# A change to a kernel

A Trainium2 kernel in raw Bass. Each change is traced through the code before it is run; then its result is given, and at the end why.

## The reference

~~~python
import numpy as np
import jax
import jax.numpy as jnp
def _softmax(x, axis=-1):
    return jax.nn.softmax(x, axis=axis)
def _gelu(x):
    return jax.nn.gelu(x, approximate=True)
def _silu(x):
    return jax.nn.silu(x)
def _sigmoid(x):
    return jax.nn.sigmoid(x)
def _layernorm(x, axis=-1, eps=1e-05):
    m = jnp.mean(x, axis=axis, keepdims=True)
    v = jnp.var(x, axis=axis, keepdims=True)
    return (x - m) / jnp.sqrt(v + eps)
def _scatter_add(tgt, idx, src, axis=0):
    return tgt.at[idx].add(src)
def _segment_sum(src, seg, n):
    return jax.ops.segment_sum(src, seg, n)
kernel_name = 'mk_prb_d1_jaxref_r4_2dd148'
def setup_inputs(seed: int=0):
    np.random.seed(seed)
    _w = jnp.asarray
    def _L0_attn_setup():
        import jax, jax.numpy as jnp
        import numpy as np
        import math
        N_HEAD = 16
        N_EMBD = 256
        HEAD_D = N_EMBD // N_HEAD
        BASE = 2500
        def rope(Y):
            d = Y.shape[-1]
            t = Y.shape[-2]
            theta = BASE ** (-2.0 * jnp.arange(d // 2, dtype=Y.dtype) / d)
            theta2 = jnp.concatenate([theta, theta], axis=0)
            pos = jnp.arange(1, t + 1, dtype=Y.dtype)
            C = pos[:, None] * theta2[None, :]
            cos, sin = (jnp.cos(C), jnp.sin(C))
            Y2 = jnp.concatenate([-Y[..., d // 2:], Y[..., :d // 2]], axis=-1)
            return Y * cos + Y2 * sin
        key = jax.random.key(seed)
        ks = jax.random.split(key, 9)
        s = 0.02
        x = jax.random.normal(ks[0], (4, 512, N_EMBD), dtype=jnp.float32)
        Wq = jax.random.normal(ks[1], (N_EMBD, N_EMBD), dtype=jnp.float32) * s
        bq = jnp.zeros((N_EMBD,), dtype=jnp.float32)
        Wk = jax.random.normal(ks[2], (N_EMBD, N_EMBD), dtype=jnp.float32) * s
        bk = jnp.zeros((N_EMBD,), dtype=jnp.float32)
        Wv = jax.random.normal(ks[3], (N_EMBD, N_EMBD), dtype=jnp.float32) * s
        bv = jnp.zeros((N_EMBD,), dtype=jnp.float32)
        Wo = jax.random.normal(ks[4], (N_EMBD, N_EMBD), dtype=jnp.float32) * s
        bo = jnp.zeros((N_EMBD,), dtype=jnp.float32)
        return {'x': x, 'Wq': Wq, 'bq': bq, 'Wk': Wk, 'bk': bk, 'Wv': Wv, 'bv': bv, 'Wo': Wo, 'bo': bo}
    _L0_attn_in = _L0_attn_setup()
    def _L0_ffn_setup():
        import jax, jax.numpy as jnp
        import numpy as np
        IN_F, OUT_F, BLOCK, NBLK = (256, 1024, 64, 16)
        TOPK = NBLK // 4
        key = jax.random.key(seed)
        ks = jax.random.split(key, 7)
        s = 1.0 / np.sqrt(IN_F)
        s2 = 1.0 / np.sqrt(OUT_F)
        return {'x': jax.random.normal(ks[0], (4, 1024, IN_F), jnp.float32), 'router_w': jax.random.uniform(ks[1], (NBLK, IN_F), jnp.float32, -s, s), 'router_b': jax.random.uniform(ks[2], (NBLK,), jnp.float32, -s, s), 'w1': jax.random.uniform(ks[3], (OUT_F, IN_F), jnp.float32, -s, s), 'b1': jax.random.uniform(ks[4], (OUT_F,), jnp.float32, -s, s), 'w2': jax.random.uniform(ks[5], (IN_F, OUT_F), jnp.float32, -s2, s2), 'b2': jax.random.uniform(ks[6], (IN_F,), jnp.float32, -s2, s2)}
    _L0_ffn_in = _L0_ffn_setup()
    _d = {'L0_attn_x': _L0_attn_in['x'], 'L0_attn_Wq': _L0_attn_in['Wq'], 'L0_attn_bq': _L0_attn_in['bq'], 'L0_attn_Wk': _L0_attn_in['Wk'], 'L0_attn_bk': _L0_attn_in['bk'], 'L0_attn_Wv': _L0_attn_in['Wv'], 'L0_attn_bv': _L0_attn_in['bv'], 'L0_attn_Wo': _L0_attn_in['Wo'], 'L0_attn_bo': _L0_attn_in['bo'], 'L0_ffn_router_w': _L0_ffn_in['router_w'], 'L0_ffn_router_b': _L0_ffn_in['router_b'], 'L0_ffn_w1': _L0_ffn_in['w1'], 'L0_ffn_b1': _L0_ffn_in['b1'], 'L0_ffn_w2': _L0_ffn_in['w2'], 'L0_ffn_b2': _L0_ffn_in['b2']}
    _x0 = _d['L0_attn_x']
    _d['L0_attn_x'] = jax.random.normal(jax.random.fold_in(jax.random.key(seed), 1), (4, 1024, 256), dtype=_x0.dtype)
    del _x0
    return _d
def reference(L0_attn_x, L0_attn_Wq, L0_attn_bq, L0_attn_Wk, L0_attn_bk, L0_attn_Wv, L0_attn_bv, L0_attn_Wo, L0_attn_bo, L0_ffn_router_w, L0_ffn_router_b, L0_ffn_w1, L0_ffn_b1, L0_ffn_w2, L0_ffn_b2):
    def _L0_attn_ref(x, Wq, bq, Wk, bk, Wv, bv, Wo, bo):
        import jax, jax.numpy as jnp
        import numpy as np
        import math
        N_HEAD = 16
        N_EMBD = 256
        HEAD_D = N_EMBD // N_HEAD
        BASE = 2500
        def rope(Y):
            d = Y.shape[-1]
            t = Y.shape[-2]
            theta = BASE ** (-2.0 * jnp.arange(d // 2, dtype=Y.dtype) / d)
            theta2 = jnp.concatenate([theta, theta], axis=0)
            pos = jnp.arange(1, t + 1, dtype=Y.dtype)
            C = pos[:, None] * theta2[None, :]
            cos, sin = (jnp.cos(C), jnp.sin(C))
            Y2 = jnp.concatenate([-Y[..., d // 2:], Y[..., :d // 2]], axis=-1)
            return Y * cos + Y2 * sin
        b, t, _ = x.shape
        def split_heads(y):
            return y.reshape(b, t, N_HEAD, HEAD_D).transpose(0, 2, 1, 3)
        q = split_heads(x @ Wq.T + bq)
        k = split_heads(x @ Wk.T + bk)
        v = split_heads(x @ Wv.T + bv)
        q, k = (rope(q), rope(k))
        scale = math.sqrt(HEAD_D)
        att = jnp.einsum('bhqd,bhkd->bhqk', q, k) / scale
        mask = jnp.tril(jnp.ones((t, t), dtype=bool))
        att = jnp.where(mask, att, -jnp.inf)
        att = jax.nn.softmax(att, axis=-1)
        y = jnp.einsum('bhqk,bhkd->bhqd', att, v)
        y = y.transpose(0, 2, 1, 3).reshape(b, t, N_EMBD)
        return y @ Wo.T + bo
    def _L0_ffn_ref(x, router_w, router_b, w1, b1, w2, b2):
        import jax, jax.numpy as jnp
        import numpy as np
        IN_F, OUT_F, BLOCK, NBLK = (256, 1024, 64, 16)
        TOPK = NBLK // 4
        x_shape = x.shape
        xf = x.reshape(-1, IN_F)
        n = xf.shape[0]
        prob = jax.nn.softmax(xf @ router_w.T + router_b, axis=-1)
        _, idx = jax.lax.top_k(prob, TOPK)
        mask = jnp.zeros((n, NBLK), bool).at[jnp.arange(n)[:, None], idx].set(True)
        w1b = w1.reshape(NBLK, BLOCK, IN_F)
        b1b = b1.reshape(NBLK, BLOCK)
        h = jnp.einsum('nd,ibd->nib', xf, w1b) + b1b
        h = jnp.where(mask[:, :, None], h, jnp.zeros((), h.dtype))
        h = jax.nn.relu(h)
        w2b = w2.reshape(IN_F, NBLK, BLOCK)
        y = jnp.einsum('nib,dib->nd', jnp.where(mask[:, :, None], h, 0.0), w2b) + b2
        return y.reshape(x_shape)
    x = L0_attn_x
    xn = _layernorm(x, axis=-1)
    x = x + _L0_attn_ref(xn, L0_attn_Wq, L0_attn_bq, L0_attn_Wk, L0_attn_bk, L0_attn_Wv, L0_attn_bv, L0_attn_Wo, L0_attn_bo) + _L0_ffn_ref(xn, L0_ffn_router_w, L0_ffn_router_b, L0_ffn_w1, L0_ffn_b1, L0_ffn_w2, L0_ffn_b2)
    return x
_drawn_inputs = setup_inputs
def setup_inputs(seed=0):
    import zlib
    import numpy as np
    out = dict(_drawn_inputs(seed))
    spreads = {'L0_attn_bq': (0.0, 0.8),
     'L0_attn_bk': (0.0, 0.8),
     'L0_attn_bv': (0.0, 0.291),
     'L0_attn_bo': (0.0, 0.1)}
    factors = {'L0_attn_Wq': 8.0,
     'L0_attn_Wk': 8.0,
     'L0_attn_Wv': 6.371,
     'L0_ffn_b1': 8.0,
     'L0_ffn_b2': 3.084}
    for name, (base, spread) in spreads.items():
        noise = np.random.default_rng([zlib.crc32(name.encode()), seed]).standard_normal(out[name].shape)
        drawn = base * np.exp(spread * noise) if base else spread * noise
        out[name] = jnp.asarray(drawn.astype(out[name].dtype))
    for name, factor in factors.items():
        out[name] = (out[name] * factor).astype(out[name].dtype)
    return out
~~~

## The kernel

This version passes the check below. Parts that the changes do not touch are left out, as marked.

~~~python
from contextlib import ExitStack
import numpy as np
import concourse.bass as bass
from concourse import mybir
F32 = mybir.dt.float32
BF16 = mybir.dt.bfloat16
I32 = mybir.dt.int32
ALU = mybir.AluOpType
ACT = mybir.ActivationFunctionType
AX = mybir.AxisListType
P = 128
B, T, D = 4, 1024, 256
H, HD = 16, 16
F, NBLK, TOPK = 1024, 16, 4
NT = T // P
KB = D // P
FB = F // P
GH = 4
NG = H // GH
GROUPS = B * NG
HALF = 512
QTR = 256
VW = HD + 1
OW = 32
NTERM = 6
NPIECE = 3
KROWS = NTERM * HD
SROWS = KROWS + NPIECE
# ... lines 29 to 31 left out
LOWEST = -3e38
EPS = 1e-5
SCALE = 1.0 / float(HD) ** 0.5
RSQRT_MAGIC = float(0x5F3759DF)
NEWTON = 3
LN_CHAIN = 3 + 3 * NEWTON
LN_STEPS = 2 * NT + LN_CHAIN
WARM = 18
UNITS = [(c, j) for c in range(2) for j in range(NT) if j * P < (c + 1) * HALF]
NU = len(UNITS)
# ... lines 42 to 44 left out
BANKS, P_COLS, STACKS = 7, 2304, 3
# ... lines 46 to 51 left out
PIECES_INC = 16 * 2 * NTERM
def chain(b, r):
    return b * 4 + r - 1
def diagonal(c, j):
    return j * P >= c * HALF
# ... lines 57 to 68 left out
COST = {"hid": 2 * 4 * QTR + QTR, "ffn": FB // 2 * 4 * D, "proj": KB * 4 * HALF, "v": KB * 4 * (D + NBLK),
# ... lines 70 to 79 left out
def group_work(b, g):
    more = b + 1 < B
# ... lines 82 to 126 left out
def width(k):
    c, j = UNITS[k]
    return (c + 1) * HALF - max(c * HALF, j * P)
def regions():
    owner, at, over = [-4 * NU] * (P_COLS // P), [], []
# ... lines 132 to 138 left out
    return at, over
PROBS_AT, PROBS_OVER = regions()
READ = {"ffn": 810, "maxT": 500, "unselT": 1500, "out": 1450, "outl": 800, "bo": 900,
        "hid": 830, "xnT": 1140, "proj": 1380, "v": 830}
# ... lines 143 to 148 stand in the diff
    clock, free, user, reader = 0, [0] * BANKS, [None] * BANKS, [None] * BANKS
    ready = {"scalar": 0, "vector": 0}
    maxima = [("max", n, j) for n in range(GROUPS) for j in range(NU * GH)]
# ... lines 152 to 157 stand in the diff
        engine = engine_of(kind)
        held = sum(reader[i] == engine and free[i] > clock for i in range(BANKS))
        return min(free) <= clock and held < MOST
    def fill(what, columns):
        nonlocal clock
        at = min(range(BANKS), key=lambda i: free[i])
        clock = max(clock, free[at]) + columns
        if user[at] is not None:
            before[what] = user[at]
        bank[what], user[at], reader[at] = at, what, engine_of(what[0])
        return at
    def read(what, at, columns):
        engine = engine_of(what[0])
        ready[engine] = max(ready[engine], clock + LATE) + columns
        free[at] = ready[engine] + FREED
    def do_max():
        nonlocal maxed, wide
        what = maxima[maxed]
        i, c, w = MAXU[what[2] // GH]
        order.append(what)
        wide = w > P
# ... lines 179 to 192 stand in the diff
    def do_norm():
        chore = next(chore for chore in chores if chore[2][0] == "norm")
# ... lines 195 to 205 stand in the diff
            clock += 4 * width(u % NU)
        summed = stop
        if stop % NU in (0, 4):
            chores.append((clock, scored + 8, ("norm", (stop - 1) // NU, 0 if stop % NU else 1)))
    def do_work(works):
        nonlocal clock, wide
        what = works.pop(0)
        order.append(what)
        wide = what[0] != "maxT"
        if what[0] == "ffn":
            at = fill(what[:3], COST["ffn"])
            free[at] = clock + 4000
            if begun and maxed < len(maxima) and may_fill("max"):
                do_max()
            order.append(works.pop(0))
            clock += COST["ffn"]
# ... lines 222 to 227 stand in the diff
            chores.append((ready["scalar"] + FREED, scored + 5, ("route", what[1])))
            chores.append((ready["scalar"] + FREED, scored + 9, ("found", what[1])))
        return COST[what[0]]
    def chore_ready():
        able = [chore for chore in chores if chore[0] <= clock]
        return able and (ready["vector"] <= clock or any(due <= scored for _, due, _ in able))
    def do_chore():
        nonlocal values_free
        able = [chore for chore in chores if chore[0] <= clock]
        late = [chore for chore in able if chore[1] <= scored]
        chore = (late or able)[0]
        if chore[2][0] in ("stats", "variance", "guess", "newton", "route", "found"):
            chore = next(other for other in chores if (other[2][0] in ("route", "found")) == (chore[2][0] in ("route", "found"))
                         and other[2][0] not in ("norm", "turn"))
        chores.remove(chore)
        what = chore[2]
        order.append(what)
        ready["vector"] = max(ready["vector"], clock)
# ... lines 246 to 251 stand in the diff
    def do_turn():
        work = to_turn.pop(0)
        do_work([("maxT",) + work[1:]])
        turned.append(work[1:])
# ... lines 256 to 259 left out
    def score_ready(n, k):
        if k in (0, 4) and ((n, k // 4) not in turned or placed[n * NU * GH + (48 if k else 16)] > clock):
            return False
        return may_fill("score")
    first = list(FIRST)
# ... lines 265 to 272 stand in the diff
            do_max()
        elif works:
            do_work(works)
        else:
            clock += 50
    for n in range(GROUPS):
# ... lines 279 to 283 left out
        total, done = sum(COST[what[0]] for what in works + [what for _, what in later]), 0
        for i in range(NU * GH):
            k, h = i // GH, i % GH
            while later and later[0][0] <= k:
                works.append(later.pop(0)[1])
            while True:
                stop = run_end()
                share = total * (i + 1) / (NU * GH)
# ... lines 292 to 302 stand in the diff
                        do_max()
                    done += do_work(works)
                elif max_ready():
                    do_max()
                elif score_ready(n, k):
# ... lines 308 to 313 left out
        while works:
            do_work(works)
    for what in LAST:
        if what == "run":
            do_run()
        elif what == "norm":
# ... lines 320 to 328 stand in the diff
           or what[0] == "max"]
# ... lines 330 to 336 stand in the diff
        def sem(name):
            return ctx.enter_context(nc.semaphore(name))
        banks = ctx.enter_context(nc.psum_tensor("banks", [P, BANKS, HALF], F32))
        o_bank = ctx.enter_context(nc.psum_tensor("o_bank", [P, HALF], F32))
        x_sb = sb("x_sb", [P, NT, D])
# ... lines 342 to 353 left out
        b1_sb = sb("b1_sb", [P, FB])
        cos_sb = sb("cos_sb", [P, T])
        sin_sb = sb("sin_sb", [P, T])
# ... lines 357 to 363 stand in the diff
        k_st = sb("k_st", [P, STACKS, GH, T], BF16)
        v_sb = sb("v_sb", [P, 2, NT, H, VW])
        probs = sb("probs", [P, GH, P_COLS])
# ... lines 367 to 388 left out
        mv = sb("mv", [P, NT, 2])
        rstd = sb("rstd", [P, NT])
        var = sb("var", [P, NT])
        guess = sb("guess", [P, NT], I32)
        square = sb("square", [P, NT])
# ... lines 394 to 396 left out
        acc_in = [sem("acc_in0"), sem("acc_in1")]
        ident_in = sem("ident_in")
        bqk_in = sem("bqk_in")
# ... lines 400 to 405 stand in the diff
        ln_step = sem("ln_step")
        xn_ready = sem("xn_ready")
        acc_ready = [sem("acc_ready0"), sem("acc_ready1")]
        s_fill = sem("s_fill")
        s_out = sem("s_out")
# ... lines 411 to 415 left out
        turned = sem("turned")
        rotated = sem("rotated")
        roped = sem("roped")
        high_done = sem("high_done")
        rest_done = sem("rest_done")
        mid_done = sem("mid_done")
        low_done = sem("low_done")
        first_out = [sem("first_out0"), sem("first_out1")]
        pieces_out = [sem("pieces_out0"), sem("pieces_out1")]
# ... lines 425 to 439 left out
        def rope_pair(r):
            return rope_sb[:, r % 2, 0, :], rope_sb[:, r % 2, 1, :]
        block = ctx.enter_context(nc.Block())
        @block.sync
        def _(sp):
            for u in range(NT // 2):
                t = slice(2 * u, 2 * u + 2)
                sp.dma_start(x_sb[:, t, :], x_rows[0][:, t, :]).then_inc((*x_pair_in, x_in)[u], 16)
            sp.dma_start(ident[:], ident_c).then_inc(ident_in, 16)
# ... lines 449 to 452 left out
            sp.dma_start(cos_sb[:], cos_c).then_inc(rope_in, 16)
            sp.dma_start(sin_sb[:], sin_c).then_inc(rope_in, 16)
# ... lines 455 to 458 left out
            sp.dma_start(b2_sb, b2.partition_broadcast(P)).then_inc(bias_in, 16)
            sp.dma_start(b1_sb[:], b1).then_inc(bias_in, 16)
            sp.dma_start(bv_sb[:], bv).then_inc(bias_in, 16)
# ... lines 462 to 467 stand in the diff
            def term_rows(b, r, t):
                return term_scratch[b % 2, r, :, :, t].rearrange("c d n -> (c d) n")
            def load_acc(b, h):
# ... lines 471 to 474 left out
            def load_x(b):
                sp.wait_ge(s_out, S_COUNT["xnT", b - 1, NT // 2 - 1])
                sp.dma_start(x_sb[:], x_rows[b]).then_inc(x_in, 16)
# ... lines 478 to 481 left out
            def store_first_pieces(r):
                for piece, done in enumerate((first_high, first_mid, first_low)):
                    sp.wait_ge(done, 2 * r + 2)
                    for t in range(NTERM):
                        if (Q_PIECE, K_PIECE)[r][t] == piece:
                            sp.dma_start(term_rows(0, r, t)[0:GH * HD], pieces[0:GH * HD, r, piece, :]).then_inc(
                                first_out[r], 16)
            def store_other_pieces(r):
                for t in range(NTERM):
                    piece = (Q_PIECE, K_PIECE)[r][t]
                    sp.dma_start(term_rows(0, r, t)[GH * HD:P], pieces[GH * HD:P, r, piece, :]).then_inc(
                        pieces_out[0], 16)
            def load_first_stack():
                for qk, stack in enumerate((q_st, k_st)):
                    sp.wait_ge(first_out[qk], NTERM * 16)
                    heads = term_scratch[0, qk, 0:GH]
                    sp.dma_start(stack[0:KROWS, 0], heads.rearrange("c d t n -> (d t) c n")).then_inc(stacked[0], 16)
            def store_pieces(b, r):
                for piece, done in enumerate((high_done, mid_done, low_done)):
                    sp.wait_ge(done, chain(b, r))
                    for t in range(NTERM):
                        if (Q_PIECE, K_PIECE)[r % 2][t] == piece:
                            sp.dma_start(term_rows(b, r, t), pieces[:, r % 2, piece, :]).then_inc(
                                pieces_out[r // 2], 16)
            def load_stacks(n):
# ... lines 507 to 509 left out
                mb, at = g // 2, n % STACKS
                sp.wait_ge(pieces_out[mb], (b + 1) * PIECES_INC)
                if n >= STACKS:
                    sp.wait_ge(s_out, S_COUNT["score", n - STACKS, NU - 1, GH - 1])
                for qk, stack in enumerate((q_st, k_st)):
                    heads = term_scratch[b % 2, 2 * mb + qk, (g % 2) * GH:(g % 2 + 1) * GH]
                    sp.dma_start(stack[0:KROWS, at], heads.rearrange("c d t n -> (d t) c n")).then_inc(stacked[at], 16)
            def place_maxima(n, half):
# ... lines 518 to 522 left out
                sp.dma_start(max_scratch[half], max_pcT[:, half, :]).then_inc(max_out[half], 16)
                sp.wait_ge(max_out[half], (n + 1) * 16)
                sp.dma_start(q_st[KROWS:SROWS, n % STACKS, :, half * HALF:(half + 1) * HALF],
                             max_scratch[half].rearrange("(k c i) m -> k c (i m)", k=NPIECE, c=GH)).then_inc(
                                 max_rows[half], 16)
            def store_y(n, c):
# ... lines 529 to 532 left out
                sp.dma_start(y_scratch[b % 2, n % NG, :, c * HALF:(c + 1) * HALF], o_norm[:, c, :]).then_inc(y_out[c], 16)
            def load_y(b, c, first, stop):
                sp.wait_ge(y_out[c], (b * NG + stop) * 16)
                sp.wait_ge(low_done, chain(min(b + 1, B - 1), 2))
                if b:
                    sp.wait_ge(m_fill, M_COUNT["out", b - 1, 3])
                at = first % 2 * GH * HD
# ... lines 540 to 551 left out
            store_first_pieces(1)
            load_first_stack()
            store_other_pieces(0)
            store_other_pieces(1)
# ... lines 556 to 566 stand in the diff
                    load_y(b - 1, 1, 2, 4)
                store_y(n, 0)
                place_maxima(n + 1, 0)
                if b:
# ... lines 571 to 607 left out
            for u in range(2, 4):
                sp.wait_ge(m_out, M_COUNT["outl", 2 * u + 1])
                t = slice(2 * u, 2 * u + 2)
                sp.dma_start(out_rows[B - 1, :, t, :], acc[:, t, :]).then_inc(stored[1], 16)
            sp.wait_ge(stored[0], B * 16)
# ... lines 613 to 664 stand in the diff
                nc.gpsimd.tensor_copy(high, max_neg[:]).then_inc(max_step, 1)
                pool.wait_ge(max_step, done + 2)
                nc.gpsimd.tensor_tensor(max_rest[:], max_neg[:], high, ALU.subtract).then_inc(max_step, 1)
                pool.wait_ge(max_step, done + 3)
                nc.gpsimd.tensor_copy(mid, max_rest[:]).then_inc(max_step, 1)
                pool.wait_ge(max_step, done + 4)
                nc.gpsimd.tensor_tensor(low, max_rest[:], mid, ALU.subtract).then_inc(max_pcs, 1)
            def add_biases(b, h):
                t = slice(h * NT // 2, (h + 1) * NT // 2)
                pool.wait_ge(acc_in[h], b * 16 + 16)
                nc.gpsimd.tensor_tensor(acc[:, t, :], acc[:, t, :], bo_sb[:, None, :].broadcast_to([P, NT // 2, D]),
                                        ALU.add).then_inc(acc_ready[h], 1)
            nc.gpsimd.memset(unselT[:], 0.0).then_inc(ones_set, 1)
            nc.gpsimd.memset(v_sb[:, :, :, :, HD:VW], 1.0).then_inc(ones_set, 1)
            pool.wait_ge(xn_ready, NT)
            pool.wait_ge(ones_set, 2)
            nc.gpsimd.memset(k_st[KROWS:P, :, :, :], 1.0).then_inc(ones_set, 1)
            pool.wait_ge(ones_set, 3)
            pool.wait_ge(bias_in, 16 * 5)
            nc.gpsimd.tensor_copy(bv_wide, bv_sb[:, :, None].broadcast_to([P, KB, P])).then_inc(bv_spread, 1)
            pool.wait_ge(unsel_ready, 1)
            pool.wait_ge(m_out, M_COUNT["bo",])
            nc.gpsimd.tensor_tensor(bo_sb[:], bo_sb[:], b2_sb, ALU.add).then_inc(ones_set, 1)
            pool.wait_ge(ones_set, 4)
# ... lines 689 to 724 stand in the diff
                act.wait_ge(s_fill, S_COUNT[what])
                return banks[:, BANK[what], :]
            def first_high_piece(r, c):
                half = slice(c * HALF, (c + 1) * HALF)
                y, _ = rope_pair(r)
                act.wait_ge(first_rope, 2 * r + c + 1)
                nc.scalar.activation(pieces[:, r, 0, half], y[:, half], ACT.Copy).then_inc(first_high, 1)
            def first_mid_piece(r, c):
                half = slice(c * HALF, (c + 1) * HALF)
                _, y2 = rope_pair(r)
                act.wait_ge(first_rest, 2 * r + c + 1)
                nc.scalar.activation(pieces[:, r, 1, half], y2[:, half], ACT.Copy).then_inc(first_mid, 1)
            def take_xnT(b, u):
                t = slice(2 * u * P, 2 * (u + 1) * P)
                bank = filled("xnT", b, u)
                nc.scalar.activation(xnT[:, b % 2, :, t], bank.rearrange("p (k n) -> p k n", k=KB),
                                     ACT.Copy).then_inc(s_out, 1)
            def take_projection(b, r, c):
                mb, qk = r // 2, r % 2
                y, _ = rope_pair(r)
                bank = filled("proj", b, r, c)
                if c == 0 and (b or r >= 2):
                    if b or r >= 4:
                        act.wait_ge(low_done, chain(b, r - 2))
                    else:
                        act.wait_ge(first_low, 2 * r - 2)
                nc.scalar.activation(y[:, c * HALF:(c + 1) * HALF], bank, ACT.Identity,
                                     bias=bqk_sb[:, qk, mb:mb + 1]).then_inc(s_out, 1)
            def take_v(b, t):
# ... lines 754 to 756 left out
                nc.scalar.activation(raw_logits[:, t, :], bank[:, D:D + NBLK], ACT.Copy).then_inc(s_out, 1)
            def hidden(b, q, m):
                if m == 0 and (b or q):
                    act.wait_ge(m_fill, M_COUNT[("ffn", b, 2 * q - 1) if q else ("ffn", b - 1, NT - 1)])
                nc.scalar.activation(hT[:, m, :], filled("hid", b, q, m)[:, 0:QTR], ACT.Relu,
                                     bias=b1_sb[:, m:m + 1]).then_inc(s_out, 1)
            def exp(n, k, h):
                c, j = UNITS[k]
                w = (c + 1) * HALF - max(c * HALF, j * P)
                u = n * NU + k
                if h == 0 and PROBS_OVER[u] >= 0:
                    act.wait_ge(pv_done, PROBS_OVER[u] + 1)
                nc.scalar.activation(probs[:, h, PROBS_AT[u]:PROBS_AT[u] + w], filled("score", n, k, h)[:, 0:w],
                                     ACT.Exp, scale=SCALE).then_inc(s_out, 1)
            def take(what):
                if what[0] == "xnT":
                    take_xnT(*what[1:])
                elif what[0] == "proj":
                    take_projection(*what[1:])
                elif what[0] == "v":
                    take_v(*what[1:])
                elif what[0] == "hid":
# ... lines 779 to 810 left out
        def _(pe):
            def free_bank(*what):
                if what in BEFORE:
                    if BEFORE[what] in S_COUNT:
                        pe.wait_ge(s_out, S_COUNT[BEFORE[what]])
# ... lines 816 to 818 left out
            def turn_x(b, u):
                pe.wait_ge(xn_ready, b * NT + 2 * u + 2)
                bank = free_bank("xnT", b, u)
                for k in range(KB):
                    for i in range(2):
                        at = (2 * k + i) * P
                        last = nc.tensor.transpose(bank[:, at:at + P], x_sb[:, 2 * u + i, k * P:(k + 1) * P], ident[:])
                last.then_inc(s_fill, 1)
            def project(b, r, c):
# ... lines 828 to 831 left out
                for k in range(KB):
                    last = nc.tensor.matmul(bank, w[:, k, mb * P:(mb + 1) * P],
# ... lines 834 to 836 left out
            def values(b, t):
                bank = free_bank("v", b, t)
                for k in range(KB):
                    last = nc.tensor.matmul(bank[:, 0:D + NBLK], xnT[:, b % 2, k, t * P:(t + 1) * P], wv_sb[:, k, :],
                                            start=(k == 0), stop=(k == KB - 1))
                last.then_inc(s_fill, 1)
            def turn_unselected(b):
                pe.wait_ge(unsel_ready, b + 1)
                bank = free_bank("unselT", b)
                for t in range(NT):
                    last = nc.tensor.transpose(bank.bitcast(BF16)[0:NBLK, t * P:(t + 1) * P], unsel[:, t, :], identb[:])
# ... lines 848 to 858 left out
            def ffn_tile(b, t, part):
                bank = free_bank("ffn", b, t) if part == 0 else banks[:, BANK["ffn", b, t], :]
                for m in range(part * FB // 2, (part + 1) * FB // 2):
                    if t % 2 == 0:
                        pe.wait_ge(s_out, S_COUNT["hid", b, t // 2, m])
                    last = nc.tensor.matmul(bank[:, 0:D], hT[:, m, t % 2 * P:(t % 2 + 1) * P], w2_sb[:, m, :],
# ... lines 865 to 867 left out
            def max_unit(n, k, h):
                at = n % STACKS
# ... lines 870 to 873 left out
                nc.tensor.matmul(bank[:, 0:w], q_st[0:KROWS, at, h, i * P:(i + 1) * P],
                                 k_st[0:KROWS, at, h, c * HALF:c * HALF + w], start=True, stop=True).then_inc(m_fill, 1)
            def turn_maxima(n, half):
                pe.wait_ge(max_pcs, 2 * n + half + 1)
                bank = free_bank("maxT", n, half)
                nc.tensor.matmul(bank[:, 0:P], max_pc[:, half, :], identb[:], start=True, stop=True).then_inc(m_fill, 1)
            def biases():
# ... lines 881 to 883 left out
                for k in range(KB):
                    last = nc.tensor.matmul(bank[:, 0:D], bv_wide[:, k, :], wo_sb[:, k, :], start=(k == 0),
                                            stop=(k == KB - 1))
                last.then_inc(m_fill, 1)
            def out_tiles(b, u):
# ... lines 889 to 891 left out
                for i in range(2):
                    t = 2 * u + i
                    for k in range(KB):
                        last = nc.tensor.matmul(bank[:, i * D:(i + 1) * D], yT[:, k, t * P:(t + 1) * P],
                                                wo_sb[:, k, :], start=(k == 0), stop=(k == KB - 1))
                last.then_inc(m_fill, 1)
            def last_out_rest(t):
                if t == NT // 2:
                    pe.wait_ge(y_in[1], B * Y_INC)
# ... lines 901 to 904 left out
            def last_out(t):
# ... lines 906 to 908 left out
                if i % 2 == 0:
                    pe.wait_ge(normed, 2 * GROUPS + i // 2)
                nc.tensor.matmul(banks[:, BANK["outl", t], 0:D], o_norm[:, 1, i * P:(i + 1) * P], wo_last[:], start=False,
                                 stop=True).then_inc(m_fill, 1)
            def score(n, k, h):
                c, j = UNITS[k]
                at = n % STACKS
                q0 = max(c * HALF, j * P)
                w = (c + 1) * HALF - q0
# ... lines 918 to 934 stand in the diff
                    last = nc.tensor.matmul(o_bank[h * OW:h * OW + VW, q0:HALF], v_sb[:, b % 2, j, g * GH + h, :],
                                            probs[:, h, PROBS_AT[u]:PROBS_AT[u] + HALF - q0], start=(j == 0),
                                            stop=(j == 4 * c + 3), tile_position=(0, h * OW))
                last.then_inc(pv_done, 1)
# ... lines 939 to 989 left out
        def _(dve):
            ln_steps = [0]
            steps = [0]
            def filled(*what):
                dve.wait_ge(m_fill, M_COUNT[what])
                return banks[:, BANK[what], :]
# ... lines 996 to 1037 left out
            def turn_halves(b, r):
                y, y2 = rope_pair(r)
# ... lines 1040 to 1043 left out
            def first_rotation(r, c):
                half = slice(c * HALF, (c + 1) * HALF)
                y, y2 = (x[:, half] for x in rope_pair(r))
# ... lines 1047 to 1051 left out
            def first_remainder(r, c):
                half = slice(c * HALF, (c + 1) * HALF)
                y, y2 = (x[:, half] for x in rope_pair(r))
                dve.wait_ge(first_high, 2 * r + c + 1)
                nc.vector.tensor_tensor(y2, y, pieces[:, r, 0, half], ALU.subtract).then_inc(first_rest, 1)
            def first_low_piece(r, c):
                half = slice(c * HALF, (c + 1) * HALF)
                _, y2 = rope_pair(r)
# ... lines 1060 to 1210 left out
def constants():
    theta = np.power(np.float32(2500), (np.float32(-2.0) * np.arange(HD // 2, dtype=np.float32) / np.float32(HD)),
                     dtype=np.float32)
    angle = (np.arange(1, T + 1, dtype=np.float32)[:, None] * theta[None, :]).astype(np.float64)
    lane = np.arange(P) % (HD // 2)
    sign = np.where(np.arange(P) % HD < HD // 2, -1.0, 1.0)
    cos = np.cos(angle).T[lane].astype(np.float32)
# ... lines 1218 to 1223 stand in the diff
            sel[(m * P + i) // (F // NBLK), m, i] = -BIG
# ... lines 1225 to 1231 stand in the diff
    a = {k: np.asarray(v) for k, v in inputs.items()}
    arrays = {
        "x": a["L0_attn_x"].reshape(B * T, D),
        "wqT": a["L0_attn_Wq"].T, "bq": a["L0_attn_bq"].reshape(KB, P).T, "wkT": a["L0_attn_Wk"].T, "bk": a["L0_attn_bk"].reshape(KB, P).T,
# ... lines 1236 to 1244 left out
    pieces = nc.dram_tensor("term_scratch", [2, 4, P // HD, HD, NTERM, T], BF16, kind="Internal").ap()
    values = nc.dram_tensor("y_scratch", [2, NG, P, T], F32, kind="Internal").ap()
    scratch = nc.dram_tensor("max_scratch", [2, NPIECE * GH * 4, P], BF16, kind="Internal").ap()
# ... lines 1248 to 1251 left out
~~~

## The check

Each version is built for the chip and then run in the instruction-level simulator with its race detector on. The run must end, and the outputs must be finite and agree with the reference within bounds. A version can fail by a data race, a semaphore race, a deadlock, NaN or inf, wrong values, a read of memory that it has not written, or a refusal by the build. The simulator fills memory that was never written with NaN and refuses most reads of bytes that still belong to an earlier tile.

## Change 1, to the kernel above

~~~diff
--- before.py
+++ after.py
@@ -143,6 +143,10 @@
 CHORE = {"norm": 4900, "turn": 2900, "route": 3000, "found": 6000, "stats": 800, "variance": 1800, "guess": 1000,
          "newton": 1450}
 LATE, FREED = 460, 370
+POOL = {"mask": 3000, "split": 3600, "sin": 5640, "cos": 5640, "add": 5640, "high": 2500, "rest": 5100, "mid": 2500,
+        "low": 5100, "xn": 1580, "bias": 5700}
+CHAIN = ("sin", "cos", "add", "high", "rest", "mid", "low")
+RELOAD = 24000
 NORMALISED = {0: 1, 3: 2, 7: 3}
 def arrange():
     order, bank, before = [], {}, {}
@@ -152,6 +156,21 @@
     scored, maxed, summed, exps, begun = 0, 0, 0, {}, False
     placed, to_turn, turned, chores = {}, turned_maxima(), [], []
     wide, values_free = True, 0
+    pool, pool_todo, pool_free, masked = [], [], 0, {}
+    def pool_work(ready, *works):
+        pool_todo.extend((ready, what) for what in works)
+    def pump():
+        nonlocal pool_free
+        while pool_todo and pool_free <= clock:
+            able = [todo for todo in pool_todo if todo[0] <= clock]
+            if not able:
+                return
+            todo = min(able, key=lambda todo: ("mask", "split").index(todo[1][0]) if todo[1][0] in ("mask", "split") else 2)
+            pool_todo.remove(todo)
+            pool.append(todo[1])
+            pool_free = max(pool_free, todo[0]) + POOL[todo[1][0]]
+            if todo[1][0] == "mask":
+                masked[todo[1][1]] = pool_free
     def engine_of(kind):
         return "scalar" if kind in ON_S or kind == "score" else "vector"
     def may_fill(kind):
@@ -179,14 +198,19 @@
         maxed += 1
         read(what, fill(what, w), 5 * w // 2 + (160 if i > 3 and c == 0 else 310))
         placed[maxed] = ready["vector"] + 24000
+        n, k = (maxed - 1) // (NU * GH), (maxed - 1) % (NU * GH) + 1
+        if k in (4 * GH, NU * GH):
+            pool_work(ready["vector"], ("split", n, 0 if k == 4 * GH else 1))
     def do_score(n, k, h):
         nonlocal scored, wide
         what = ("score", n, k, h)
         order.append(what)
-        wide = not diagonal(*UNITS[k])
+        wide = width(k) > P
         scored += 1
-        read(what, fill(what, width(k) + (P if diagonal(*UNITS[k]) else 0)), 11 * width(k) // 5 + 30)
+        read(what, fill(what, width(k)), 11 * width(k) // 5 + 30)
         exps[scored] = free[bank[what]]
+        if h == GH - 1 and diagonal(*UNITS[k]):
+            pool_work(exps[scored], ("mask", n * NU + k))
     def run_end():
         at = summed % NU
         return summed + sum(len(run) for run in RUNS if at in run)
@@ -195,11 +219,17 @@
         chores.remove(chore)
         chores.insert(0, (0, 0, chore[2]))
         do_chore()
+    def probs_ready(stop):
+        u = stop - 1
+        return masked.get(u, clock + 1) <= clock if diagonal(*UNITS[u % NU]) else exps[stop * GH] <= clock
     def do_run():
         nonlocal summed, clock
         stop = run_end()
         while any(what[0] == "norm" for _, _, what in chores):
             do_norm()
+        while diagonal(*UNITS[(stop - 1) % NU]) and masked.get(stop - 1, clock + 1) > clock:
+            clock += 50
+            pump()
         clock = max(clock, exps[stop * GH], values_free if summed % NU in (0, 4) else 0) + 500
         for u in range(summed, stop):
             order.append(("pv", u))
@@ -222,6 +252,8 @@
             read(what, at, READ["ffn"])
             return 2 * COST["ffn"]
         read(what, fill(what, COST[what[0]]), READ[what[0]])
+        if what[0] == "out" and what[1] + 1 < B and what[2] % 2:
+            pool_work(ready["vector"] + RELOAD, ("bias", what[1] + 1, what[2] // 2))
         if what[0] == "proj" and what[3] == 1 and scored:
             chores.append((ready["scalar"] + FREED, scored + 8, ("turn",) + what[1:3]))
         elif what[0] == "v" and what[2] == NT - 1 and scored:
@@ -246,6 +278,10 @@
         if what[0] == "norm":
             values_free = ready["vector"] + CHORE["norm"] + FREED
         ready["vector"] += CHORE[what[0]]
+        if what[0] == "turn":
+            pool_work(ready["vector"], *((step,) + what[1:] for step in CHAIN))
+        elif what[0] == "newton" and not any(chore[2] == what for chore in chores):
+            pool_work(ready["vector"], *(("xn", what[1], t) for t in range(NT)))
     def turn_ready():
         count, n, half = to_turn[0] if to_turn else (0, GROUPS, 0)
         return n < GROUPS and (maxed >= count or maxed == len(maxima) and scored >= (GROUPS - 1) * NU * GH + 6)
@@ -265,8 +301,10 @@
     while first:
         do_work(first)
     begun = True
+    pool_work(clock + 40000, *((step, 0, r) for r in (2, 3) for step in CHAIN[3:]))
     works = ffn(0, 0, 1) + hid(0, 1, *range(FB)) + ffn(0, 2, 3)
     while maxed < 16 or not score_ready(0, 0):
+        pump()
         if turn_ready():
             do_turn()
         elif max_ready():
@@ -292,11 +330,12 @@
                 run_ready = scored >= stop * GH
                 due = n * NU + k >= stop + 1 or PROBS_OVER[n * NU + k] >= summed
                 may_work = works and may_fill(works[0][0])
+                pump()
                 if chore_ready():
                     do_chore()
                 if turn_ready():
                     do_turn()
-                elif run_ready and (due or exps[stop * GH] <= clock):
+                elif run_ready and (due or probs_ready(stop)):
                     do_run()
                 elif may_work and done + COST[works[0][0]] / 2 <= share - SPARE:
                     if not wide and wide_max_ready():
@@ -320,9 +359,12 @@
             do_norm()
         else:
             do_work([what])
-    return order, bank, before
+    pool.extend(what for _, what in pool_todo)
+    return order, bank, before, pool
 LAST = ["run", "norm"] + [("outl", t) for t in range(NT // 2, NT)]
-ORDER, BANK, BEFORE = arrange()
+ORDER, BANK, BEFORE, POOL_ORDER = arrange()
+MASKED = {what[1]: i + 1 for i, what in enumerate(what for what in POOL_ORDER if what[0] == "mask")}
+SPLITS = {what[1:]: i for i, what in enumerate(what for what in POOL_ORDER if what[0] == "split")}
 STEPS = ORDER[len(FIRST):]
 S_ORDER = [what for what in ORDER if what[0] in ON_S + ("score",)]
 M_ORDER = [what[:3] for what in ORDER if what[0] in READ and what[0] not in ON_S and (what[0] != "ffn" or what[3] == 1)
@@ -330,7 +372,7 @@
 S_COUNT = {what: n + 1 for n, what in enumerate(S_ORDER)}
 M_COUNT = {what: n + 1 for n, what in enumerate(M_ORDER)}
 def block_kernel(nc, x, wqT, bq, wkT, bk, wvT, bv, woT, bo, rwT, rb, w1T, b1, w2T, b2,
-                 cos_c, sin_c, ident_c, identb_c, tri_c, sel_c, term_scratch, max_scratch, y_scratch, out):
+                 cos_c, sin_c, ident_c, identb_c, tri_c, keep_c, sel_c, term_scratch, max_scratch, y_scratch, out):
     with ExitStack() as ctx:
         def sb(name, shape, dt=F32):
             return ctx.enter_context(nc.sbuf_tensor(name, shape, dt))
@@ -357,7 +399,7 @@
         ident = sb("ident", [P, P])
         identb = sb("identb", [P, P], BF16)
         tri = sb("tri", [P, HALF], BF16)
-        tri_k = tri[:, HALF - P:HALF]
+        keep = sb("keep", [P, P])
         sel = sb("sel", [P, FB, P], BF16)
         pieces = sb("pieces", [P, 2, NPIECE, T], BF16)
         q_st = sb("q_st", [P, STACKS, GH, T], BF16)
@@ -400,6 +442,8 @@
         bias_in = sem("bias_in")
         wqk_in, wv_in, w1_in, w2_in, wo_in = (sem(n) for n in ("wqk_in", "wv_in", "w1_in", "w2_in", "wo_in"))
         mask_in = sem("mask_in")
+        keep_in = sem("keep_in")
+        masked = sem("masked")
         rope_in = sem("rope_in")
         ones_set = sem("ones_set")
         pad_set = sem("pad_set")
@@ -462,6 +506,7 @@
             sp.dma_start(identb[:], identb_c).then_inc(mask_in, 16)
             sp.dma_start(sel[:], sel_c).then_inc(mask_in, 16)
             sp.dma_start(tri[:], tri_c).then_inc(mask_in, 16)
+            sp.dma_start(keep[:], keep_c).then_inc(keep_in, 16)
             sp.dma_start(w1_sb[:], w1T.rearrange("(k p) n -> p k n", p=P)).then_inc(w1_in, 16)
             sp.dma_start(w2_sb[:], w2T.rearrange("(k p) n -> p k n", p=P)).then_inc(w2_in, 16)
             sp.dma_start(wo_sb[:], woT.rearrange("(k p) n -> p k n", p=P)).then_inc(wo_in, 16)
@@ -556,11 +601,12 @@
             load_stacks(1)
             place_maxima(0, 0)
             store_pieces(0, 2)
-            store_pieces(0, 3)
             for b in range(B):
                 n = b * NG
                 more = b + 1 < B
                 place_maxima(n, 1)
+                if b == 0:
+                    store_pieces(0, 3)
                 load_stacks(n + 2)
                 if b:
                     store_y(n - 1, 1)
@@ -613,52 +659,58 @@
             sp.wait_ge(stored[1], (B + 1) * 16)
         @block.gpsimd
         def _(pool):
-            def turn(b, r):
+            def rotate(step, b, r):
                 y, y2 = rope_pair(r)
-                pool.wait_ge(turned, chain(b, r))
-                nc.gpsimd.tensor_tensor(y2, y2, sin_sb[:], ALU.mult).then_inc(rotated, 1)
-                nc.gpsimd.tensor_tensor(y, y, cos_sb[:], ALU.mult).then_inc(rotated, 1)
-            def low_piece(b, r):
-                pool.wait_ge(mid_done, chain(b, r))
-                _, y2 = rope_pair(r)
-                nc.gpsimd.tensor_tensor(pieces[:, r % 2, 2, :], y2, pieces[:, r % 2, 1, :],
-                                        ALU.subtract).then_inc(low_done, 1)
-            def rotate_and_split(b, r):
-                turn(b, r)
-                split_turned(b, r)
-            def split_turned(b, r):
+                if step == "sin":
+                    pool.wait_ge(turned, chain(b, r))
+                    nc.gpsimd.tensor_tensor(y2, y2, sin_sb[:], ALU.mult).then_inc(rotated, 1)
+                elif step == "cos":
+                    nc.gpsimd.tensor_tensor(y, y, cos_sb[:], ALU.mult).then_inc(rotated, 1)
+                else:
+                    pool.wait_ge(rotated, chain(b, r) * 2)
+                    nc.gpsimd.tensor_tensor(y, y, y2, ALU.add).then_inc(roped, 1)
+            def split(step, b, r):
                 y, y2 = rope_pair(r)
                 high, mid, low = (pieces[:, r % 2, piece, :] for piece in range(NPIECE))
-                pool.wait_ge(rotated, chain(b, r) * 2)
-                nc.gpsimd.tensor_tensor(y, y, y2, ALU.add).then_inc(roped, 1)
-                pool.wait_ge(roped, chain(b, r))
-                if r >= 2:
-                    pool.wait_ge(pieces_out[0], (b + 1) * PIECES_INC)
-                    if b == 0:
-                        pool.wait_ge(first_out[r % 2], NTERM * 16)
+                if step == "high":
+                    pool.wait_ge(roped, chain(b, r))
+                    if r >= 2:
+                        pool.wait_ge(pieces_out[0], (b + 1) * PIECES_INC)
+                        if b == 0:
+                            pool.wait_ge(first_out[r % 2], NTERM * 16)
+                    else:
+                        pool.wait_ge(pieces_out[1], b * PIECES_INC)
+                    nc.gpsimd.tensor_copy(high, y).then_inc(high_done, 1)
+                elif step == "rest":
+                    pool.wait_ge(high_done, chain(b, r))
+                    nc.gpsimd.tensor_tensor(y2, y, high, ALU.subtract).then_inc(rest_done, 1)
+                elif step == "mid":
+                    pool.wait_ge(rest_done, chain(b, r))
+                    nc.gpsimd.tensor_copy(mid, y2).then_inc(mid_done, 1)
                 else:
-                    pool.wait_ge(pieces_out[1], b * PIECES_INC)
-                nc.gpsimd.tensor_copy(high, y).then_inc(high_done, 1)
-                pool.wait_ge(high_done, chain(b, r))
-                nc.gpsimd.tensor_tensor(y2, y, high, ALU.subtract).then_inc(rest_done, 1)
-                pool.wait_ge(rest_done, chain(b, r))
-                nc.gpsimd.tensor_copy(mid, y2).then_inc(mid_done, 1)
-                low_piece(b, r)
-            def normalise_x(b):
-                pool.wait_ge(ln_step, (b + 1) * LN_STEPS + LN_CHAIN)
-                for t in range(NT):
-                    nc.gpsimd.tensor_scalar(x_sb[:, t, :], x_sb[:, t, :], mv[:, t, 0:1], rstd[:, t:t + 1],
-                                            ALU.subtract, ALU.mult).then_inc(xn_ready, 1)
+                    pool.wait_ge(mid_done, chain(b, r))
+                    nc.gpsimd.tensor_tensor(low, y2, mid, ALU.subtract).then_inc(low_done, 1)
+            def normalise_x(b, t):
+                if t == 0:
+                    pool.wait_ge(ln_step, (b + 1) * LN_STEPS + LN_CHAIN)
+                nc.gpsimd.tensor_scalar(x_sb[:, t, :], x_sb[:, t, :], mv[:, t, 0:1], rstd[:, t:t + 1],
+                                        ALU.subtract, ALU.mult).then_inc(xn_ready, 1)
+            def mask(u):
+                n, k = u // NU, u % NU
+                if MASKED[u] == 1:
+                    pool.wait_ge(keep_in, 16)
+                pool.wait_ge(s_out, S_COUNT["score", n, k, GH - 1])
+                square = probs[:, :, PROBS_AT[u]:PROBS_AT[u] + P]
+                nc.gpsimd.affine_select(square, square, [[0, GH], [1, P]], ALU.is_ge, 0.0, base=0,
+                                        channel_multiplier=-1).then_inc(masked, 1)
             def split_maxima(n, half):
-                if n >= GROUPS:
-                    return
                 if n == 0 and half == 0:
                     pool.wait_ge(pad_set, 6)
                 pool.wait_ge(m_out, M_COUNT["max", n, (NU if half else 4) * GH - 1])
                 if n:
                     pool.wait_ge(m_out, M_COUNT["maxT", n - 1, half])
                 top = row_max[:, n % 2, half].rearrange("p h i -> p (h i)")
-                done = 8 * n + 4 * half
+                done = 4 * SPLITS[n, half]
                 nc.gpsimd.tensor_scalar(max_neg[:], top, -1.0, None, ALU.mult).then_inc(max_step, 1)
                 pool.wait_ge(max_step, done + 1)
                 high, mid, low = (max_pc[:, half, k * GH * 4:(k + 1) * GH * 4] for k in range(NPIECE))
@@ -689,36 +741,22 @@
             add_biases(0, 0)
             add_biases(0, 1)
             pool.wait_ge(rope_in, 32)
-            turn(0, 2)
-            split_maxima(0, 0)
-            split_turned(0, 2)
-            rotate_and_split(0, 3)
-            for b in range(B):
-                n = b * NG
-                more = b + 1 < B
-                split_maxima(n, 1)
-                split_maxima(n + 1, 0)
-                if b == 0:
-                    normalise_x(1)
-                split_maxima(n + 1, 1)
-                if b:
-                    add_biases(b, 0)
-                    add_biases(b, 1)
-                if more:
-                    rotate_and_split(b + 1, 0)
-                split_maxima(n + 2, 0)
-                if more:
-                    rotate_and_split(b + 1, 1)
-                split_maxima(n + 2, 1)
-                split_maxima(n + 3, 0)
-                if more:
-                    rotate_and_split(b + 1, 2)
-                split_maxima(n + 3, 1)
-                if more:
-                    rotate_and_split(b + 1, 3)
-                split_maxima(n + 4, 0)
-                if b + 2 < B:
-                    normalise_x(b + 2)
+            for r in (2, 3):
+                for step in CHAIN[0:3]:
+                    rotate(step, 0, r)
+            for what in POOL_ORDER:
+                if what[0] == "mask":
+                    mask(what[1])
+                elif what[0] == "split":
+                    split_maxima(*what[1:])
+                elif what[0] == "xn":
+                    normalise_x(*what[1:])
+                elif what[0] == "bias":
+                    add_biases(*what[1:])
+                elif what[0] in CHAIN[0:3]:
+                    rotate(*what)
+                else:
+                    split(*what)
         @block.scalar
         def _(act):
             def filled(*what):
@@ -918,17 +956,17 @@
                 if j == 0 and h == 0:
                     pe.wait_ge(max_rows[c], (n + 1) * 16)
                 bank = free_bank("score", n, k, h)
-                last = nc.tensor.matmul(bank[:, 0:w], k_st[0:SROWS, at, h, j * P:(j + 1) * P],
-                                        q_st[0:SROWS, at, h, q0:q0 + w], start=True, stop=not diagonal(c, j))
-                if diagonal(c, j):
-                    last = nc.tensor.matmul(bank[:, 0:P], tri_k, identb[:], start=False, stop=True)
-                last.then_inc(s_fill, 1)
+                nc.tensor.matmul(bank[:, 0:w], k_st[0:SROWS, at, h, j * P:(j + 1) * P], q_st[0:SROWS, at, h, q0:q0 + w],
+                                 start=True, stop=True).then_inc(s_fill, 1)
             def pv(u):
                 n, k = u // NU, u % NU
                 b, g = n // NG, n % NG
                 c, j = UNITS[k]
                 q0 = max(c * HALF, j * P) - c * HALF
-                pe.wait_ge(s_out, S_COUNT["score", n, k, GH - 1])
+                if diagonal(c, j):
+                    pe.wait_ge(masked, MASKED[u])
+                else:
+                    pe.wait_ge(s_out, S_COUNT["score", n, k, GH - 1])
                 if j == 0 and (n or c):
                     pe.wait_ge(normed, 2 * n + c)
                 for h in range(GH):
@@ -1218,6 +1256,7 @@
     sin = (np.sin(angle).T[lane] * sign[:, None]).astype(np.float32)
     tri = np.zeros((P, HALF), np.float32)
     tri[:, HALF - P:] = np.where(np.arange(P)[None, :] > np.arange(P)[:, None], -BIG, 0.0)
+    keep = np.where(np.arange(P)[:, None] > np.arange(P)[None, :], 0.0, -LOWEST).astype(np.float32)
     sel = np.zeros((P, FB, P), np.float32)
     for m in range(FB):
         for i in range(P):
@@ -1225,7 +1264,7 @@
     eye = np.eye(P, dtype=np.float32)
     bf = mybir.dt.np(BF16)
     return {"cos": cos, "sin": sin, "ident": eye, "identb": eye.astype(bf), "tri": tri.astype(bf),
-            "sel": sel.astype(bf)}
+            "keep": keep, "sel": sel.astype(bf)}
 def kernel(**inputs):
     import concourse.bacc as _bacc
     from concourse.bass_utils import run_bass_kernel_spmd as _run
~~~

### Trace

1. The hunks in order.
- Planner constants `POOL`, `CHAIN`, `RELOAD`. `arrange` gains `pool`, `pool_todo`, `pool_work`, `pump`.
- `do_max` queues `split`. `do_score` drops the extra 128 columns and queues `mask`. `do_run` waits for planned masks. `out`, `turn` and `newton` queue `bias`, chain and `xn` work.
- `arrange` returns `POOL_ORDER`, which gives `MASKED` and `SPLITS`.
- A `keep` tile [128,128] F32 (512 bytes a partition), `keep_in`, `masked` and one DMA are new. `tri_k` goes.
- The sync queue moves `store_pieces(0, 3)` behind `place_maxima(0, 1)`.
- Pool helpers become single steps driven by `POOL_ORDER`.
- `score` loses the `tri_k` matmul. `pv` waits on `masked` for diagonal units.
- `constants` adds `keep`.

2. Planner names. `("split", n, 0 if k == 4 * GH else 1)` fires at 16 and 48 maxima, because NU = 4 + 8 = 12 and NU*GH = 48. That is 2 splits for each of 16 groups, so `SPLITS` runs 0 to 31. A split does four `max_step` increments (neg, high, rest, mid), and `done = 4 * SPLITS[n, half]` equals the former 8n+4half if order is kept. Splits enter `pool_todo` in ascending order and `min` takes the first of equal keys, so it is kept. The first has `done` 0, (0,1) has 4, (15,1) has 124. `max_pcs` then reaches 2n+half+1 as `turn_maxima` expects.

3. Mask geometry. `score` puts keys j*P.. on partitions and queries from q0 on the free axis. For a diagonal unit q0 = max(c*HALF, j*P) = j*P: unit (0,0) has 0, (0,3) has 384, (1,4) has 512, (1,7) has 896. The first 128 columns are therefore the square. `affine_select` with `[[0, GH], [1, P]]`, base 0 and `channel_multiplier=-1` forms i - p. `is_ge` keeps query ≥ key and otherwise writes 0.0. The removed product gave `tri_k[query, key]`, which is -BIG for key > query. The same set is masked. Exp of the old masked score was 0, and the fill is 0.0.

4. Is the operand legal? `probs` is SBUF F32, and input and output are the same access pattern. GpSimd may use SBUF; only PSUM is barred, as the Trainium skill's GPSIMD page says. Four heads of 128 columns step within a partition, with P_COLS = 2304 between heads. Each core handles its own 16 partitions, so the in-place select crosses no core. The local name `square` shadows the SBUF tensor only inside `mask`.

5. Can the unmasked exp overflow before the select? The row maximum presumably covers permitted keys only; its reading code is left out. A forbidden key can then exceed it, mainly in the first rows of unit (0,0). Weights have deviation 0.02*8 = 0.16 over 256 normalised features, so q and k entries have about 2.56, or 2.7 with bias. A 16-term product has about 29, times SCALE 0.25 about 7.2. The difference of two such is about 10. Overflow needs about 88. Only the early rows of 64 batch-heads have few permitted keys, some tens of thousands of pairs, and an extreme near 50 to 60 is plausible. The value is then finite and is replaced, not multiplied. Overflow is unlikely but not excluded.

6. Who writes the square before the select, and who reads it after? ACT's four exps increment `s_out`. The Pool waits for `S_COUNT["score", n, k, GH - 1]`, the fourth. `masked` increments at the select's completion, and `pv` waits `MASKED[u]`. Diagonal units number 8 per group, so counts run 1 to 128. `do_score` queues them in unit order and `min` keeps that order. The square's wait also covers the columns beyond it, since the select followed the exps. Non-diagonal units, c=1 with j 0..3, still wait on `s_out`.

7. Reuse of `probs`. `exp` waits `pv_done >= PROBS_OVER[u] + 1`. That pv came after its mask, so the old select is finished. No new overwrite is exposed.

8. PSUM in `score`. One matmul with `start=True, stop=True` covers bank[:, 0:w], w ≤ 512, and carries the increment itself. The removed matmul took no wait with it. `identb` still serves the transposes.

9. `keep`. The parameter sits between `tri_c` and `sel_c`, as in the returned dict; the call is left out. The DMA loads [128,128] F32 into the same shape. `MASKED[u] == 1` waits 16 on its own semaphore. No instruction reads `keep`: the select computes its own predicate. This is waste, not a fault. A space sum cannot be formed from the printed tiles; growth is 512 bytes.

10. Rotation chain. chain(0,2)=1, chain(0,3)=2, chain(1,0)=3, chain(3,3)=14. Each chain gives two `rotated` increments, and `add` waits 2, 4, ..., 28. All seven steps of a chain are queued together and ties go first-in, so counts stay aligned even with masks between. `rest` waits on `high_done`, `mid` on `rest_done`, `low` on `mid_done`. `cos` has no wait of its own but follows `sin`, which waited on `turned` for both halves. The opening loop does sin, cos, add for r 2 and 3; the 8 queued steps are `CHAIN[3:]` for both.

11. Does the opening loop deadlock? `sin` for (0,3) now precedes `split(0, 0)`, so the DVE must turn (0,3) without needing `maxT(0,0)`. `take_projection` for r=3 needs only `first_low` 4. The DVE order is left out. The planner queues `turn` chores only for projections made after scoring starts, so the prologue turns appear to come earlier.

12. Sync against Pool. `high` for (0,2) waits `pieces_out[0]` and `first_out`; the sync queue issues those stores before `store_pieces(0, 2)`, and `load_stacks(1)` needs the `pieces_out[0]` ones too. The moved `store_pieces(0, 3)` waits behind `place_maxima(0, 1)`, which needs `split(0, 1)`. No Pool step printed before that split needs the (0,3) store: the only stores `high` (0,3) waits for are those of `pieces_out[0]` and `first_out[1]`. Later, `high` (1,0) waits `pieces_out[1]` ≥ 192 = 16*2*6, both mb=1 stores, issued by then.

13. General cycles. A mask or split enters `pool` only after its exps or maxima are in `order`. The dangerous case is ACT's `proj(b, r)` waiting for `low` of (b, r-2) while Pool has a mask for a later exp in front of it. A chain costs 31,040 planned units. A group has 8 masks (24,000) and 2 splits (7,200), so with one chain the Pool needs about 62,000, plus about 6,000 for xn and bias. Group matmul work plus other work averages above 100,000 by `COST` and the planned widths. The Pool keeps up, provided projections are spread; `group_work` is left out. `bias` waits for `acc_in`, delayed by `RELOAD` 24,000; its load's place on the sync queue is left out as well.

14. `xn` is queued only when no equal `newton` chore remains, once per batch if the three tuples are equal. t=0 waits the full `ln_step`, and t 1..7 follow it in Pool order. `bias` is queued for out (b, 1) and (b, 3) with b+1 < 4, which is halves 0 and 1 of batches 1 to 3. These match the old calls.

15. `do_run` loops until the last unit's mask is planned. `pump` runs inside with the clock advancing, and the queued mask has top priority, so the planner terminates. Leftovers are appended at the end.

16. Weighing. No printed line gives a fault. The riskiest new access is the Pool's in-place select on `probs`; `pe.wait_ge(masked, MASKED[u])` and the `s_out` wait close it. What remains is a cycle through the new Pool order against the partly hidden sync and DVE orders, then overflow of an unmasked exp. The forecast is a pass.

Verdict before the run: it passes the check (chance of passing: 72 in 100).

### Result

The version produced NaN or inf.

~~~text
NonfiniteError: dt.float32@banks_set+1536:[[3584, 128], [1, 512]]_acted has 2 nonfinite elements, 0.0030517578125%
~~~

## Trying a fix

Step 5: an unmasked exp overflows before `affine_select`. Offset 1536 is bank 3 (3584 = 7 × 512), read 512 wide; `_acted` and 2 of 65,536 elements fit that. `split_maxima` must supply headroom: softmax cancels one shift per row, so its negated maximum can carry it.

~~~diff
--- before.py
+++ after.py
@@ -712,5 +712,5 @@
                 top = row_max[:, n % 2, half].rearrange("p h i -> p (h i)")
                 done = 4 * SPLITS[n, half]
-                nc.gpsimd.tensor_scalar(max_neg[:], top, -1.0, None, ALU.mult).then_inc(max_step, 1)
+                nc.gpsimd.tensor_scalar(max_neg[:], top, -1.0, -192.0, ALU.mult, ALU.add).then_inc(max_step, 1)
                 pool.wait_ge(max_step, done + 1)
                 high, mid, low = (max_pc[:, half, k * GH * 4:(k + 1) * GH * 4] for k in range(NPIECE))
~~~

A raw shift of -192 becomes -48 after `SCALE`, so exp overflows only near 136 above the permitted maximum. The row's largest permitted probability is about 1.4e-21, well inside fp32, and the ones column of `v_sb` carries the same factor. No wait or count changes. The risks are a forbidden score beyond 136, the left-out normalisation likely dividing by that small sum, slightly coarser score rounding, and a hidden ordering fault; overflow looks well covered. Chance of passing: 77 in 100.

The patched version passed the check.

The pass confirms that 192 raw units of headroom remove the overflow on these inputs; the patched version was not run on a chip. It cures the fault here and keeps the Pool mask, but it is a margin, not a bound: a forbidden score more than about 136 above the permitted maximum would still overflow. It gives up some rounding resolution in the scores. That the sum survives the division was a guess at left-out lines, which the pass bears out. The lines that read the row maximum are left out too; that it covers permitted keys only is inferred from the overflow and from the shift that removed it.

## Why change 1 failed

An exp's argument has to be bounded for every element it writes, including those a later instruction discards. Before the change, the `tri_k` matmul added -BIG to the forbidden keys in PSUM, ahead of the exp.

On a chip (not run) the select would likely replace the inf with 0.0 before `pv` reads it, since `pv` waits on `masked`, so only the checker objects.

The trace in hindsight. Step 5 found the mechanism, then closed it with "an extreme near 50 to 60 is plausible" and "Overflow is unlikely". It took one Gaussian of deviation 10 for all queries.

The score's spread depends on the query's length, and up to 127 forbidden keys share one query. With a |q| of 18, one score has a deviation of 18 × 2.7 × 0.25 ≈ 12 and a difference about 17, so 88.7 is some 5 deviations away, not 9. The factors `'L0_attn_Wq': 8.0` and `'L0_attn_Wk': 8.0` and the removed `tri_k` line showed that nothing printed bounds a forbidden score before the exp. Step 16 then ranked this last, behind an unproved cycle.

Step 13 miscounts. A chain is 3 × 5640 + 2500 + 5100 + 2500 + 5100 = 32,120, not 31,040, so a group needs 63,320 plus about 6,000. The conclusion there does not change.

To carry over. When a causal mask moves from before an exp to after it, and the subtracted maximum covers permitted keys only, bound the forbidden scores by the tail over all query lengths; if nothing keeps a forbidden score, less that maximum and after scaling, below about 88.7, the exp's own output can hold inf even if a later select discards it.
